# A change to a kernel

A Trainium2 kernel in Tile for eight cores. Each change is traced through the code before it is run; then its result is given, and at the end why.

## The inputs

From the reference program:

~~~python
kernel_name = 'mk_recurrent_d1_jaxref_r8_56355d'
~~~

The reference program's inputs, by name, type and shape, before any split over the cores:

~~~text
L0_attn_x: bfloat16 [4, 1024, 256]
L0_attn_w_q: bfloat16 [256, 256]
L0_attn_w_k: bfloat16 [256, 64]
L0_attn_w_v: bfloat16 [256, 64]
L0_attn_w_o: bfloat16 [256, 256]
L0_attn_attn_norm_w: bfloat16 [256]
L0_attn_moe_norm_w: bfloat16 [256]
L0_attn_gate_w: bfloat16 [256, 8]
L0_attn_w1: bfloat16 [8, 256, 128]
L0_attn_w3: bfloat16 [8, 256, 128]
L0_attn_w2: bfloat16 [8, 128, 256]
L0_ffn_gate_w: bfloat16 [704, 256]
L0_ffn_up_w: bfloat16 [704, 256]
L0_ffn_down_w: bfloat16 [256, 704]
L0_ffn_gate_s: bfloat16 [704]
L0_ffn_up_s: bfloat16 [704]
L0_ffn_down_s: bfloat16 [256]
~~~

## The kernel

This version passes the check below. Lines that stand in the diff are not repeated here, as marked.

~~~python
import numpy as np
import concourse.bass as bass
import concourse.tile as tile
from concourse import mybir
from concourse.masks import make_identity
F32 = mybir.dt.float32
BF = mybir.dt.bfloat16
FP = mybir.dt.float16
FR = mybir.dt.float32r
AF = mybir.ActivationFunctionType
ALU = mybir.AluOpType
AX = mybir.AxisListType
ET = mybir.EngineType
# ... lines 14 to 26 stand in the diff
        c, s = np.cos(ang.astype(np.float64)) * scale, np.sin(ang.astype(np.float64)) * scale
        cc = np.repeat(c, 2, axis=-1)
        ss = np.stack([-s, s], axis=-1).reshape(cc.shape)
# ... lines 30 to 53 stand in the diff
        tc.psum_pool(name="pss", bufs=2) as pss,
# ... lines 55 to 218 stand in the diff
            V.tensor_tensor(q1[:], pq[:].rearrange("p (h f) -> p h f", h=16), qc.unsqueeze(1).to_broadcast([128, 16, 16]), ALU.mult)
            qv = pq[:].rearrange("p (h f t) -> p h f t", h=16, t=2)
# ... lines 221 to 265 stand in the diff
            for b in range(nb):
                last = b == nb - 1
                lo = 64 if last else 0
# ... lines 269 to 282 stand in the diff
                        for r in range(4):
                            PE.matmul(O[lo:128, 4 * g + r, :], pt[:, gg, r * w:(r + 1) * w], Va[:, b, g, :],
                                      start=first, stop=last, skip_group_check=True)
                            first = False
            rz = wk.tile([128, 16], F32, name="rz")
# ... lines 288 to 293 stand in the diff
            aoT = wk.tile([128, 2, 128], FP, name="aoT")
            V.tensor_copy(aoT[:], pat[:])
            po = psm.tile([128, 256], F32, name="po", tag="m")
            for c in range(2):
                PE.matmul(po[:], aoT[:, c], wo[:, c], start=c == 0, stop=c == 1)
            s1 = wk.tile([128, 256], F32, name="s1")
            V.tensor_tensor(s1[:], po[:], xno[:, j], ALU.add)
            sq = wk.tile([128, 256], BF, name="sq")
            ss = wk.tile([128, 1], F32, name="ss")
            S.activation(sq[:], s1[:], AF.Square, accum_out=ss[:])
# ... lines 304 to 317 stand in the diff
            lg = wk.tile([128, 8], F32, name="lg")
            V.tensor_copy(lg[:], pl[:])
            mx = wk.tile([128, 8], F32, name="mx")
            V.max(mx[:], lg[:])
            nb_ = wk.tile([128, 1], F32, name="nb_")
            V.tensor_scalar(nb_[:], mx[:, 0:1], mx[:, 1:2], -0.5, ALU.add, ALU.mult)
            th = wk.tile([128, 8], F32, name="th")
            S.activation(th[:], lg[:], AF.Tanh, bias=nb_[:])
            ge = wk.tile([128, 8], F32, name="ge")
            V.tensor_scalar(ge[:], lg[:], mx[:, 1:2], 0.25, ALU.is_ge, ALU.mult)
            cw = wk.tile([128, 8], BF, name="cw")
            V.scalar_tensor_tensor(cw[:], th[:], 1.0, ge[:], ALU.add, ALU.mult)
            hT = wk.tile([128, 8, 128], BF, name="hT")
            for hh in range(2):
                pg = psm.tile([128, 4, 128], F32, name="pg2", tag="m")
                pu = psm.tile([128, 4, 128], F32, name="pu2", tag="m")
                for e4 in range(4):
# ... lines 335 to 340 stand in the diff
                for e4 in range(4):
                    e = hh * 4 + e4
                    PE.matmul(pc[:, e4], cw[:, e:e + 1].to_broadcast([128, 128]), ident[:], start=True, stop=True)
                sg = wk.tile([128, 4, 128], BF, name="sg2")
                th2 = wk.tile([128, 4, 128], BF, name="th2")
                S.activation(th2[:], pg[:], AF.Tanh, scale=0.5)
                V.scalar_tensor_tensor(sg[:], th2[:], 1.0, pg[:], ALU.add, ALU.mult)
                su = wk.tile([128, 4, 128], BF, name="su2")
                V.tensor_tensor(su[:], pu[:], sg[:], ALU.mult)
                V.tensor_tensor(hT[:, hh * 4:hh * 4 + 4], pc[:], su[:], ALU.mult)
            py = psm.tile([128, 256], F32, name="py2", tag="m")
            for e in range(8):
                PE.matmul(py[:], hT[:, e], w2[:, e], start=e == 0, stop=e == 7)
# ... lines 354 to 367 stand in the diff
~~~

## The check

Each version is built for the chip and then run in the instruction-level simulator with its race detector on. The run must end, and the outputs must be finite and agree with the reference within bounds. A version can fail by a data race, a semaphore race, a deadlock, NaN or inf, wrong values, a read of memory that it has not written, or a refusal by the build. The simulator fills memory that was never written with NaN and refuses most reads of bytes that still belong to an earlier tile. Tile gives a tile its slot at its first write; tiles of one tag take their slots in the order in which the code first writes them, while other ready work may be reordered; a deadlock over slots is found when the kernel is built.

## Change 1, to the kernel above

~~~diff
--- before.py
+++ after.py
@@ -14,13 +14,14 @@
 EPS = 1e-5
 NEG = -30000.0
 def input_shard_spec():
-    return {"L0_attn_x": (("core_a", "core_b"), None, None)}
+    return {}
 def _tables():
     half = 8
     inv = 1.0 / (10000.0 ** (np.arange(half, dtype=np.float64) / half))
     part = np.arange(128)
-    par, i64 = part // 64, part % 64
-    posk = 128 * np.arange(8)[None, :] + (2 * i64 + par)[:, None]
+    a, i64 = part % 2, part // 2
+    par = np.stack([a, 1 - a])
+    posk = 128 * np.arange(8)[None, None, :] + (2 * i64 + par)[:, :, None]
     posq = 256 * np.arange(4)[None, None, :] + 2 * part[None, :, None] + np.arange(2)[:, None, None]
     def cs(pos, scale):
         ang = pos[..., None].astype(np.float32) * inv.astype(np.float32)
@@ -30,24 +31,16 @@
         return cc, ss
     kc, ks = cs(posk, 1.0)
     qc, qs = cs(posq, 0.25)
-    tk = np.concatenate([kc.reshape(128, 128), ks.reshape(128, 128)], 1)
     mrow = -1.5 * np.sqrt(np.log(1.0 + posq))
-    tq = np.concatenate([qc.reshape(2, 128, 64), qs.reshape(2, 128, 64), mrow], 2)
-    iq = np.arange(64)
-    mask = np.zeros((2, 128, 64), np.float32)
-    for p in range(2):
-        mask[p] = np.where((2 * i64 + par)[:, None] > 2 * iq[None, :] + p, NEG, 0.0)
-    return tk.astype(np.float32), tq.astype(np.float32), mask.astype(np.float32)
+    mask = np.where((2 * i64 + par)[:, :, None] > 2 * np.arange(64)[None, None, :] + np.arange(2)[:, None, None], NEG, 0.0)
+    tab = np.concatenate([kc.reshape(2, 128, 128), ks.reshape(2, 128, 128), qc.reshape(2, 128, 64), qs.reshape(2, 128, 64), mrow, mask], 2)
+    return tab.astype(np.float32)
 def kernel(tc, ins, outs):
     nc = tc.nc
     out = outs[0]
     V, S, G, PE = nc.vector, nc.scalar, nc.gpsimd, nc.tensor
-    tk_np, tq_np, mask_np = _tables()
-    tk_d = nc.inline_tensor(tk_np, name="tabk")
-    tq_d = nc.inline_tensor(tq_np, name="tabq")
-    mask_d = nc.inline_tensor(mask_np, name="tabm")
+    tab_d = nc.inline_tensor(_tables(), name="tabs")
     x = ins["L0_attn_x"]
-    xv = x[0].rearrange("(j i p) d -> i j p d", i=128, p=2)
     with (
         tc.sbuf_pool(name="cst", bufs=1) as cst,
         tc.sbuf_pool(name="wk", bufs=2) as wk,
@@ -55,164 +48,145 @@
         tc.psum_pool(name="pso", bufs=1) as pso,
         tc.psum_pool(name="psm", bufs=3) as psm,
     ):
-        xs = cst.tile([128, 4, 2, 256], BF, name="xs")
-        for j in range(4):
-            nc.sync.dma_start(out=xs[:, j], in_=xv[:, j])
         wq = cst.tile([128, 2, 384], BF, name="wq")
-        nc.scalar.dma_start(out=wq[:, :, 0:256], in_=ins["L0_attn_w_q"].rearrange("(c d) n -> d c n", d=128))
-        nc.scalar.dma_start(out=wq[:, :, 256:320], in_=ins["L0_attn_w_k"].rearrange("(c d) n -> d c n", d=128))
-        nc.scalar.dma_start(out=wq[:, :, 320:384], in_=ins["L0_attn_w_v"].rearrange("(c d) n -> d c n", d=128))
-        anB = cst.tile([128, 256], BF, name="anB")
-        nc.scalar.dma_start(out=anB[:], in_=ins["L0_attn_attn_norm_w"][:].partition_broadcast(128))
-        tabk = cst.tile([128, 256], F32, name="tabk_s")
-        nc.scalar.dma_start(out=tabk[:], in_=tk_d[:, :])
-        p_sp = nc.sync.partition_id() % 2
-        tabq = cst.tile([128, 132], F32, name="tabq_s")
-        nc.sync.dma_start(out=tabq[:], in_=tq_d[bass.ds(p_sp, 1), :, :].rearrange("a p f -> (a p) f"))
-        maskf = cst.tile([128, 64], F32, name="maskf")
-        nc.sync.dma_start(out=maskf[:], in_=mask_d[bass.ds(p_sp, 1), :, :].rearrange("a p f -> (a p) f"))
-        xo = cst.tile([128, 4, 256], BF, name="xo")
-        nc.sync.dma_start(out=xo[:], in_=xv[:, :, bass.ds(p_sp, 1), :].rearrange("i j a d -> i j (a d)"))
-        gT = cst.tile([128, 2, 704], BF, name="gT")
-        uT = cst.tile([128, 2, 704], BF, name="uT")
-        dT = cst.tile([128, 6, 256], BF, name="dT")
-        for c in range(2):
-            nc.sync.dma_start_transpose(gT[:, c, :], ins["L0_ffn_gate_w"][:, c * 128:(c + 1) * 128])
-            nc.sync.dma_start_transpose(uT[:, c, :], ins["L0_ffn_up_w"][:, c * 128:(c + 1) * 128])
-        for k in range(6):
-            n = 128 if k < 5 else 64
-            nc.sync.dma_start_transpose(dT[0:n, k, :], ins["L0_ffn_down_w"][:, k * 128:k * 128 + n])
+        S.dma_start(out=wq[:, :, 256:320], in_=ins["L0_attn_w_k"].rearrange("(c d) n -> d c n", d=128))
+        S.dma_start(out=wq[:, :, 320:384], in_=ins["L0_attn_w_v"].rearrange("(c d) n -> d c n", d=128))
+        S.dma_start(out=wq[:, :, 0:256], in_=ins["L0_attn_w_q"].rearrange("(c d) n -> d c n", d=128))
+        nwT = cst.tile([128, 2, 2], BF, name="nwT")
+        S.dma_start(out=nwT[:, 0], in_=ins["L0_attn_attn_norm_w"][:].rearrange("(c d) -> d c", d=128))
+        pid = nc.sync.partition_id()
+        p_sp = pid % 2
+        xb = x[bass.ds(pid // 2, 1), :, :].rearrange("b (j i p) d -> i (b j) p d", i=128, p=2)
+        xs = cst.tile([128, 2, 4, 256], BF, name="xs")
+        tab = cst.tile([128, 452], F32, name="tab_s")
+        for jj in range(2):
+            for a in range(2):
+                nc.sync.dma_start(out=xs[:, a, 2 * jj:2 * jj + 2], in_=xb[:, 2 * jj:2 * jj + 2, bass.ds(p_sp if a == 0 else 1 - p_sp, 1), :].rearrange("i j a d -> i j (a d)"))
+            if jj == 0:
+                nc.sync.dma_start(out=tab[:], in_=tab_d[bass.ds(p_sp, 1), :, :].rearrange("a p f -> (a p) f"))
+        tabk_c = tab[:, 0:128].rearrange("p (b f) -> p b f", b=8)
+        tabk_s = tab[:, 128:256].rearrange("p (b f t) -> p b f t", b=8, t=2)
+        maskf = tab[:, 388:452]
+        gn = cst.tile([128, 2, 6, 256], BF, name="gn")
+        for n, nm in enumerate(("L0_ffn_gate_w", "L0_ffn_up_w")):
+            nc.sync.dma_start(out=gn[:, n, 0:5], in_=ins[nm][0:640, :].rearrange("(k p) d -> p k d", p=128))
+            nc.sync.dma_start(out=gn[:, n, 5], in_=ins[nm][576:704, :])
+        dn = cst.tile([128, 2, 704], BF, name="dn")
+        nc.sync.dma_start(out=dn[:], in_=ins["L0_ffn_down_w"].rearrange("(c p) i -> p c i", p=128))
         sc_b = cst.tile([128, 2, 6], BF, name="sc_b")
-        V.memset(sc_b[:], 0.0)
+        dsT = cst.tile([128, 2], BF, name="dsT")
+        nc.sync.dma_start(out=dsT[:], in_=ins["L0_ffn_down_s"][:].rearrange("(c d) -> d c", d=128))
         for n, nm in enumerate(("L0_ffn_gate_s", "L0_ffn_up_s")):
-            nc.scalar.dma_start(out=sc_b[:, n, 0:5], in_=ins[nm][0:640].rearrange("(k p) -> p k", p=128))
-            nc.scalar.dma_start(out=sc_b[0:64, n, 5:6], in_=ins[nm][640:704].rearrange("(k p) -> p k", p=64))
-        dsB = cst.tile([128, 256], BF, name="dsB")
-        nc.scalar.dma_start(out=dsB[:], in_=ins["L0_ffn_down_s"][:].partition_broadcast(128))
-        mnB = cst.tile([128, 256], BF, name="mnB")
-        nc.scalar.dma_start(out=mnB[:], in_=ins["L0_attn_moe_norm_w"][:].partition_broadcast(128))
+            nc.sync.dma_start(out=sc_b[:, n, 0:5], in_=ins[nm][0:640].rearrange("(k p) -> p k", p=128))
+            nc.sync.dma_start(out=sc_b[:, n, 5:6], in_=ins[nm][576:704].rearrange("(k p) -> p k", p=128))
         wo = cst.tile([128, 2, 256], BF, name="wo")
-        nc.scalar.dma_start(out=wo[:], in_=ins["L0_attn_w_o"].rearrange("(c d) n -> d c n", d=128))
+        nc.sync.dma_start(out=wo[:], in_=ins["L0_attn_w_o"].rearrange("(c d) n -> d c n", d=128))
         gw = cst.tile([128, 2, 8], BF, name="gw")
-        nc.scalar.dma_start(out=gw[:], in_=ins["L0_attn_gate_w"].rearrange("(c d) n -> d c n", d=128))
+        nc.sync.dma_start(out=gw[:], in_=ins["L0_attn_gate_w"].rearrange("(c d) n -> d c n", d=128))
+        nc.sync.dma_start(out=nwT[:, 1], in_=ins["L0_attn_moe_norm_w"][:].rearrange("(c d) -> d c", d=128))
         w1 = cst.tile([128, 2, 8, 128], BF, name="w1")
         w3 = cst.tile([128, 2, 8, 128], BF, name="w3")
         w2 = cst.tile([128, 8, 256], BF, name="w2")
         for c in range(2):
-            nc.scalar.dma_start(out=w1[:, c], in_=ins["L0_attn_w1"][:, c * 128:(c + 1) * 128, :].rearrange("e d i -> d e i"))
-            nc.scalar.dma_start(out=w3[:, c], in_=ins["L0_attn_w3"][:, c * 128:(c + 1) * 128, :].rearrange("e d i -> d e i"))
-        nc.scalar.dma_start(out=w2[:], in_=ins["L0_attn_w2"].rearrange("e i d -> i e d"))
+            nc.sync.dma_start(out=w1[:, c], in_=ins["L0_attn_w1"][:, c * 128:(c + 1) * 128, :].rearrange("e d i -> d e i"))
+            nc.sync.dma_start(out=w3[:, c], in_=ins["L0_attn_w3"][:, c * 128:(c + 1) * 128, :].rearrange("e d i -> d e i"))
+        nc.sync.dma_start(out=w2[:], in_=ins["L0_attn_w2"].rearrange("e i d -> i e d"))
+        epsb = cst.tile([128, 2], F32, name="epsb")
+        V.memset(epsb[:, 0:1], EPS)
+        V.memset(epsb[:, 1:2], EPS * EPS)
+        dum = cst.tile([128, 2], F32, name="dum")
+        S.activation(dum[:, 0:1], epsb[:, 0:1], AF.Sqrt)
+        mhalf = cst.tile([128, 1], F32, name="mhalf")
+        G.memset(mhalf[:], -0.5)
+        identf = cst.tile([128, 128], F32, name="identf")
+        make_identity(nc, identf[:])
+        identh = cst.tile([128, 128], FP, name="identh")
+        V.tensor_copy(identh[:], identf[:])
         ident = cst.tile([128, 128], BF, name="ident")
-        make_identity(nc, ident[:])
-        mhalf = cst.tile([128, 8], F32, name="mhalf")
-        G.memset(mhalf[:], -0.5)
-        Kp = cst.tile([128, 8, 2, 2, 64], FP, name="Kp")
-        G.memset(Kp[:], 0.0)
-        G.memset(Kp[:, :, :, :, 48:49], 1.0)
-        Qp = cst.tile([128, 4, 2, 4, 2, 64], FP, name="Qp")
-        G.memset(Qp[:], 0.0)
+        V.tensor_copy(ident[:], identf[:])
+        Kp = cst.tile([128, 8, 4, 64], FP, name="Kp")
+        V.memset(Kp[:, :, :, 48:64].bitcast(mybir.dt.uint16), 0x3C00)
+        Qp = cst.tile([128, 4, 16, 64], FP, name="Qp")
+        G.memset(Qp[:, :, :, 48:64], 0.0)
         Va = cst.tile([128, 8, 4, 17], FP, name="Va")
         G.memset(Va[:, :, :, 16:17], 1.0)
-        epsb = cst.tile([128, 1], F32, name="epsb")
-        V.memset(epsb[:], EPS)
         wr = cst.tile([128, 2, 384], FR, name="wr")
+        S.copy(wr[:, :, 256:384], wq[:, :, 256:384])
         for c in range(2):
-            G.tensor_copy(wr[:, c], wq[:, c])
-        identf = cst.tile([128, 128], F32, name="identf")
-        make_identity(nc, identf[:])
-        identr = cst.tile([128, 128], FR, name="identr")
-        G.tensor_copy(identr[:], identf[:])
-        identh = cst.tile([128, 128], FP, name="identh")
-        G.tensor_copy(identh[:], identf[:])
-        maskb = cst.tile([128, 64], BF, name="maskb")
-        G.tensor_copy(maskb[:], maskf[:])
-        scf = cst.tile([128, 2, 6], F32, name="scf")
-        G.tensor_copy(scf[:], sc_b[:])
-        sch = cst.tile([128, 6], F32, name="sch")
-        G.tensor_scalar(sch[:], scf[:, 0], 0.5, 0.0, ALU.mult, ALU.add)
-        scp = cst.tile([128, 6], F32, name="scp")
-        G.tensor_tensor(scp[:], sch[:], scf[:, 1], ALU.mult)
-        for k in range(6):
-            n = 128 if k < 5 else 64
-            G.tensor_tensor(dT[0:n, k, :], dT[0:n, k, :], dsB[0:n, :], ALU.mult)
-        xnT = cst.tile([128, 2, 4, 2, 2, 64], FR, name="xnT")
-        xqT = cst.tile([128, 2, 4, 128], FR, name="xqT")
+            for gp in range(2):
+                S.copy(wr[:, c, 128 * gp:128 * gp + 128].rearrange("p (r g f) -> p r g f", r=4, g=2),
+                       wq[:, c, 128 * gp:128 * gp + 128].rearrange("p (g r f) -> p r g f", r=4, g=2))
+        nwf = cst.tile([128, 2, 2], F32, name="nwf")
+        V.tensor_copy(nwf[:, 0], nwT[:, 0])
+        xnT = cst.tile([128, 2, 4, 128, 2], FR, name="xnT")
         xoT = cst.tile([128, 2, 4, 128], FP, name="xoT")
         xno = cst.tile([128, 4, 256], FP, name="xno")
         KT = cst.tile([128, 2, 8, 128], FP, name="KT")
         QT = cst.tile([128, 2, 4, 4, 128], FP, name="QT")
-        p_v = nc.vector.partition_id() % 2
-        for j in range(4):
-            st = wk.tile([128, 2, 6], F32, name="st")
-            mv = wk.tile([128, 2, 2], F32, name="mv")
+        gTu = cst.tile([128, 2, 6, 2, 128], BF, name="gTu")
+        dT = cst.tile([128, 6, 2, 128], BF, name="dT")
+        gff = cst.tile([128, 4, 256], BF, name="gff")
+        hd = cst.tile([128, 6, 512], BF, name="hd")
+        mine = [cst.tile([128, 256], BF, name=f"mine{j}") for j in range(4)]
+        every = [cst.tile([128, 8, 256], BF, name=f"every{j}") for j in range(4)]
+        lnst = {}
+        def stats(jj):
+            st = cst.tile([128, 4, 6], F32, name=f"st{jj}")
+            mv = cst.tile([128, 4, 2], F32, name=f"mv{jj}")
             for a in range(2):
-                V.bn_stats(st[:, a], xs[:, j, a])
-                V.bn_aggr(mv[:, a], st[:, a])
-            sd = wk.tile([128, 2], F32, name="sd")
-            S.activation(sd[:], mv[:, :, 1], AF.Sqrt, bias=epsb[:])
-            rs = wk.tile([128, 2], F32, name="rs")
-            V.reciprocal(rs[:], sd[:])
-            v2 = wk.tile([128, 2], F32, name="v2")
-            V.tensor_tensor(v2[:], mv[:, :, 1], rs[:], ALU.mult)
-            V.tensor_tensor(v2[:], v2[:], rs[:], ALU.mult)
-            sd2 = wk.tile([128, 2], F32, name="sd2")
-            S.activation(sd2[:], v2[:], AF.Sqrt, bias=epsb[:])
-            rr = wk.tile([128, 2], F32, name="rr")
-            V.reciprocal(rr[:], sd2[:])
-            V.tensor_tensor(rr[:], rr[:], rs[:], ALU.mult)
-            h = wk.tile([128, 2, 256], F32, name="h")
+                for u in range(2):
+                    V.bn_stats(st[:, 2 * a + u], xs[:, a, 2 * jj + u])
+                    V.bn_aggr(mv[:, 2 * a + u], st[:, 2 * a + u])
+            sd = cst.tile([128, 6], F32, name=f"sd{jj}")
+            S.activation(sd[:, 0:4], mv[:, :, 1], AF.Sqrt, bias=epsb[:, 1:2], scale=1.0 + EPS)
+            S.activation(sd[:, 4:6], mv[:, 0:2, 1], AF.Sqrt, bias=epsb[:, 0:1])
+            rr = cst.tile([128, 6], F32, name=f"rr{jj}")
+            V.reciprocal(rr[:], sd[:])
+            lnst[jj] = (mv, rr)
+            if jj == 1:
+                S.activation(dum[:, 1:2], sd[:, 0:1], AF.Exp)
+        def prep(j):
+            mv, rr = lnst[j // 2]
+            u = j % 2
             xc = wk.tile([128, 2, 256], F32, name="xc")
             for a in range(2):
-                V.tensor_scalar(xc[:, a], xs[:, j, a], mv[:, a, 0:1], rr[:, a:a + 1], ALU.subtract, ALU.mult)
-                G.tensor_tensor(h[:, a], xc[:, a], anB[:], ALU.mult)
-            rso = wk.tile([128, 2], F32, name="rso")
-            V.tensor_copy(rso[:, 0:1], mv[:, bass.ds(p_v, 1), 0])
-            V.tensor_copy(rso[:, 1:2], rs[:, bass.ds(p_v, 1)])
-            V.tensor_scalar(xno[:, j], xo[:, j], rso[:, 0:1], rso[:, 1:2], ALU.subtract, ALU.mult)
+                (V if a == 0 else G).tensor_scalar(xc[:, a], xs[:, a, j], mv[:, 2 * a + u, 0:1], rr[:, 2 * a + u:2 * a + u + 1], ALU.subtract, ALU.mult)
             for c in range(2):
                 pT = psm.tile([128, 2, 128], F32, name="pT", tag="m")
                 for a in range(2):
-                    PE.transpose(pT[:, a], h[:, a, c * 128:(c + 1) * 128], identf[:])
-                S.copy(xnT[:, c, j], pT[:].rearrange("p a (h i) -> p h a i", h=2))
-            pX = psm.tile([128, 2, 128], FP, name="pX", tag="m")
-            for c in range(2):
-                PE.transpose(pX[:, c], xno[:, j, c * 128:(c + 1) * 128], identh[:])
-            S.copy(xoT[:, :, j], pX[:])
-            V.tensor_copy(xqT[:, :, j, :].rearrange("p c (h i) -> p c h i", h=2),
-                          xnT[:, :, j, :, bass.ds(p_v, 1), :].rearrange("p c h a i -> p c h (a i)"))
+                    PE.transpose(pT[:, a], xc[:, a, c * 128:(c + 1) * 128], identf[:])
+                S.activation(xnT[:, c, j].rearrange("p i a -> p a i"), pT[:], AF.Copy, scale=nwf[:, 0, c:c + 1])
             pk = psm.tile([128, 2, 128], F32, name="pk", tag="m")
             for hh in range(2):
                 for c in range(2):
-                    PE.matmul(pk[:, hh], xnT[:, c, j, hh].rearrange("p a i -> p (a i)"), wr[:, c, 256:384], start=c == 0, stop=c == 1)
+                    PE.matmul(pk[:, hh], xnT[:, c, j, 64 * hh:64 * hh + 64].rearrange("p i a -> p (i a)"), wr[:, c, 256:384], start=c == 0, stop=c == 1)
+            pq = psm.tile([128, 256], F32, name="pq", tag="m")
+            for c in range(2):
+                PE.matmul(pq[:], xnT[:, c, j, :, 0], wr[:, c, 0:256], start=c == 0, stop=c == 1)
             b0 = 2 * j
-            kv = pk[:, :, 0:64].rearrange("p h (g f t) -> p h g f t", g=4, t=2)
-            tc_ = tabk[:, 0:128].rearrange("p (b f) -> p b f", b=8)[:, b0:b0 + 2]
-            ts_ = tabk[:, 128:256].rearrange("p (b f t) -> p b f t", b=8, t=2)[:, b0:b0 + 2]
             k1 = wk.tile([128, 2, 4, 16], F32, name="k1")
             k2 = wk.tile([128, 2, 4, 8, 2], F32, name="k2")
             k3 = wk.tile([128, 2, 4, 16], F32, name="k3")
-            for hh in range(2):
-                V.tensor_tensor(k1[:, hh], pk[:, hh, 0:64].rearrange("p (g f) -> p g f", g=4),
-                                tc_[:, hh].unsqueeze(1).to_broadcast([128, 4, 16]), ALU.mult)
-                for t in range(2):
-                    V.tensor_tensor(k2[:, hh, :, :, t], kv[:, hh, :, :, 1 - t], ts_[:, hh, :, t].unsqueeze(1).to_broadcast([128, 4, 8]), ALU.mult)
+            V.tensor_tensor(k1[:], pk[:, :, 0:64].rearrange("p h (g f) -> p h g f", g=4),
+                            tabk_c[:, b0:b0 + 2].unsqueeze(2).to_broadcast([128, 2, 4, 16]), ALU.mult)
+            kv = pk[:, :, 0:64].rearrange("p h (g f t) -> p h g f t", g=4, t=2)
+            for t in range(2):
+                V.tensor_tensor(k2[:, :, :, :, t], kv[:, :, :, :, 1 - t],
+                                tabk_s[:, b0:b0 + 2, :, t].unsqueeze(2).to_broadcast([128, 2, 4, 8]), ALU.mult)
+            S.copy(Va[:, b0:b0 + 2, :, 0:16], pk[:, :, 64:128].rearrange("p h (g f) -> p h g f", g=4))
             G.tensor_tensor(k3[:], k1[:], k2[:].rearrange("p h g f t -> p h g (f t)"), ALU.add)
-            for hh in range(2):
-                kph = Kp[:, b0 + hh].rearrange("p x y s -> p (x y) s")
-                G.tensor_copy(kph[:, :, 0:16], k3[:, hh])
-                G.tensor_copy(kph[:, :, 32:48], k3[:, hh])
-                G.tensor_tensor(kph[:, :, 16:32], k3[:, hh], kph[:, :, 0:16], ALU.subtract)
-            S.copy(Va[:, b0:b0 + 2, :, 0:16], pk[:, :, 64:128].rearrange("p h (g f) -> p h g f", g=4))
+            kp = Kp[:, b0:b0 + 2].rearrange("p b g s -> p (b g) s")
+            k3v = k3[:].rearrange("p h g f -> p (h g) f")
+            G.tensor_copy(kp[:, :, 0:16], k3v)
+            G.tensor_copy(kp[:, :, 32:48], k3v)
+            G.tensor_tensor(kp[:, :, 16:32], k3v, kp[:, :, 0:16], ALU.subtract)
             pkt = psm.tile([128, 2, 2, 128], FP, name="pkt", tag="m")
             for hh in range(2):
                 for gp in range(2):
-                    PE.transpose(pkt[:, gp, hh], Kp[:, b0 + hh, gp].rearrange("p g s -> p (g s)"), identh[:])
-            V.tensor_copy(KT[:, :, b0:b0 + 2, :], pkt[:])
-            pq = psm.tile([128, 256], F32, name="pq", tag="m")
-            for c in range(2):
-                PE.matmul(pq[:], xqT[:, c, j], wr[:, c, 0:256], start=c == 0, stop=c == 1)
-            qc = tabq[:, 16 * j:16 * j + 16]
-            qs = tabq[:, 64 + 16 * j:64 + 16 * j + 16].rearrange("p (f t) -> p f t", t=2)
+                    PE.transpose(pkt[:, gp, hh], Kp[:, b0 + hh, 2 * gp:2 * gp + 2].rearrange("p g s -> p (g s)"), identh[:])
+            (V.tensor_copy if j > 1 else S.copy)(KT[:, :, b0:b0 + 2, :], pkt[:])
+            qc = tab[:, 256 + 16 * j:272 + 16 * j]
+            qs = tab[:, 320 + 16 * j:336 + 16 * j].rearrange("p (f t) -> p f t", t=2)
             q1 = wk.tile([128, 16, 16], F32, name="q1")
             q2 = wk.tile([128, 16, 8, 2], F32, name="q2")
             q3 = wk.tile([128, 16, 16], F32, name="q3")
@@ -221,45 +195,75 @@
             for t in range(2):
                 V.tensor_tensor(q2[:, :, :, t], qv[:, :, :, 1 - t], qs[:, :, t].unsqueeze(1).to_broadcast([128, 16, 8]), ALU.mult)
             V.tensor_tensor(q3[:], q1[:], q2[:].rearrange("p h f t -> p h (f t)"), ALU.add)
+            qp = Qp[:, j]
+            S.copy(qp[:, :, 0:32].rearrange("p h (u f) -> p h u f", u=2), q3[:].unsqueeze(2).to_broadcast([128, 16, 2, 16]))
             l1 = wk.tile([128, 16], F32, name="l1")
             V.tensor_reduce(l1[:], q3[:], axis=AX.X, op=ALU.add, apply_absolute_value=True)
-            for gp in range(2):
-                qd = Qp[:, j, gp]
-                src = q3[:, 8 * gp:8 * gp + 8].rearrange("p (g r) f -> p r g f", g=2)
-                G.tensor_copy(qd[:, :, :, 0:16], src)
-                G.tensor_copy(qd[:, :, :, 16:32], src)
-                V.tensor_tensor(qd[:, :, :, 32:48], src, qd[:, :, :, 0:16], ALU.subtract)
-                V.tensor_scalar(qd[:, :, :, 48], l1[:, 8 * gp:8 * gp + 8].rearrange("p (g r) -> p r g", g=2), tabq[:, 128 + j:129 + j], None, ALU.mult)
+            V.tensor_scalar(qp[:, :, 48], l1[:], tab[:, 384 + j:385 + j], None, ALU.mult)
+            V.tensor_tensor(qp[:, :, 32:48], q3[:], qp[:, :, 0:16], ALU.subtract)
             pqt = psm.tile([128, 2, 4, 128], FP, name="pqt", tag="m")
             for gp in range(2):
                 for r in range(4):
-                    PE.transpose(pqt[:, gp, r], Qp[:, j, gp, r].rearrange("p g s -> p (g s)"), identh[:])
-            V.tensor_copy(QT[:, :, j], pqt[:])
-        gff = cst.tile([128, 4, 256], BF, name="gff")
-        hd = cst.tile([128, 6, 512], BF, name="hd")
-        for k in range(6):
-            n = 128 if k < 5 else 64
+                    PE.transpose(pqt[:, gp, r], Qp[:, j, 8 * gp + 2 * r:8 * gp + 2 * r + 2].rearrange("p g s -> p (g s)"), identh[:])
+            (V.tensor_copy if j > 1 else S.copy)(QT[:, :, j], pqt[:])
+        def prep_own(j):
+            mv, rr = lnst[j // 2]
+            u = j % 2
+            G.tensor_scalar(xno[:, j], xs[:, 0, j], mv[:, u, 0:1], rr[:, 4 + u:5 + u], ALU.subtract, ALU.mult)
+            pX = psm.tile([128, 2, 128], FP, name="pX", tag="m")
+            for c in range(2):
+                PE.transpose(pX[:, c], xno[:, j, c * 128:(c + 1) * 128], identh[:])
+            S.copy(xoT[:, :, j], pX[:])
+        scf = cst.tile([128, 2, 6], F32, name="scf")
+        sch = cst.tile([128, 6], F32, name="sch")
+        scp = cst.tile([128, 6], F32, name="scp")
+        dsf = cst.tile([128, 2], F32, name="dsf")
+        def ffn_weights():
+            G.tensor_copy(nwf[:, 1], nwT[:, 1])
+            G.tensor_copy(scf[:], sc_b[:])
+            G.tensor_scalar(sch[:], scf[:, 0], 0.5, 0.0, ALU.mult, ALU.add)
+            G.tensor_tensor(scp[:], sch[:], scf[:, 1], ALU.mult)
+            G.memset(scp[0:64, 5:6], 0.0)
+            G.tensor_scalar(dsf[:], dsT[:], 0.5, 0.0, ALU.mult, ALU.add)
+            for c in range(2):
+                G.tensor_scalar(dn[:, c], dn[:, c], dsf[:, c:c + 1], 0.0, ALU.mult, ALU.add)
+            for n in range(2):
+                for k0 in (0, 4):
+                    kn = min(4, 6 - k0)
+                    pw = psm.tile([128, 4, 2, 128], BF, name="pw", tag="m")
+                    for k in range(kn):
+                        for c in range(2):
+                            PE.transpose(pw[:, k, c], gn[:, n, k0 + k, c * 128:(c + 1) * 128], ident[:])
+                    S.copy(gTu[:, n, k0:k0 + kn], pw[:, 0:kn])
+            for k0 in (0, 4):
+                kn = min(4, 6 - k0)
+                pw = psm.tile([128, 4, 2, 128], BF, name="pw", tag="m")
+                for k in range(kn):
+                    i0 = 128 * (k0 + k) if k0 + k < 5 else 576
+                    for c in range(2):
+                        PE.transpose(pw[:, k, c], dn[:, c, i0:i0 + 128], ident[:])
+                S.copy(dT[:, k0:k0 + kn], pw[:, 0:kn])
+        def ffn_hidden(k):
             pg = psm.tile([128, 512], F32, name="pg", tag="m")
             pu = psm.tile([128, 512], F32, name="pu", tag="m")
             for c in range(2):
-                PE.matmul(pg[0:n, :], gT[:, c, k * 128:k * 128 + n], xoT[:, c].rearrange("p j i -> p (j i)"), start=c == 0, stop=c == 1)
-            for c in range(2):
-                PE.matmul(pu[0:n, :], uT[:, c, k * 128:k * 128 + n], xoT[:, c].rearrange("p j i -> p (j i)"), start=c == 0, stop=c == 1)
+                PE.matmul(pg[:], gTu[:, 0, k, c], xoT[:, c].rearrange("p j i -> p (j i)"), start=c == 0, stop=c == 1)
+            for c in range(2):
+                PE.matmul(pu[:], gTu[:, 1, k, c], xoT[:, c].rearrange("p j i -> p (j i)"), start=c == 0, stop=c == 1)
             th = wk.tile([128, 512], BF, name="thf")
-            S.activation(th[0:n, :], pg[0:n, :], AF.Tanh, scale=sch[0:n, k:k + 1])
+            S.activation(th[:], pg[:], AF.Tanh, scale=sch[:, k:k + 1])
             sg = wk.tile([128, 512], BF, name="sg")
-            V.scalar_tensor_tensor(sg[0:n, :], th[0:n, :], 1.0, pg[0:n, :], ALU.add, ALU.mult)
-            V.scalar_tensor_tensor(hd[0:n, k, :], pu[0:n, :], scp[0:n, k:k + 1], sg[0:n, :], ALU.mult, ALU.mult)
-        for j in range(4):
+            V.scalar_tensor_tensor(sg[:], th[:], 1.0, pg[:], ALU.add, ALU.mult)
+            V.scalar_tensor_tensor(hd[:, k, :], pu[:], scp[:, k:k + 1], sg[:], ALU.mult, ALU.mult)
+        def ffn_out(j):
             py = psm.tile([128, 256], F32, name="py", tag="m")
             for k in range(6):
-                n = 128 if k < 5 else 64
-                PE.matmul(py[:], hd[0:n, k, j * 128:(j + 1) * 128], dT[0:n, k, :], start=k == 0, stop=k == 5)
+                PE.matmul(py[:], hd[:, k, j * 128:(j + 1) * 128], dT[:, k].rearrange("p c i -> p (c i)"), start=k == 0, stop=k == 5)
             th = wk.tile([128, 256], BF, name="thg")
-            S.activation(th[:], py[:], AF.Tanh, scale=0.5)
+            S.activation(th[:], py[:], AF.Tanh)
             V.scalar_tensor_tensor(gff[:, j], th[:], 1.0, py[:], ALU.add, ALU.mult)
-        mine = cst.tile([128, 4, 256], BF, name="mine")
-        for j in range(4):
+        Os = {}
+        def attn(j):
             O = pso.tile([128, 16, 17], F32, name="O")
             nb = 2 * j + 2
             first = True
@@ -269,14 +273,14 @@
                 w = 128 - lo
                 for gp in range(2):
                     sp = pss.tile([128, 2, 512], F32, name="sp")
+                    diag = b >= 2 * j
                     for gg in range(2):
-                        g = 2 * gp + gg
-                        diag = b >= 2 * j
                         PE.matmul(sp[:, gg, 0:4 * w], KT[64 * gg:64 * gg + 49, gp, b, :], QT[64 * gg:64 * gg + 49, gp, j, :, lo:128], start=True, stop=not diag)
-                        if diag:
+                    if diag:
+                        for gg in range(2):
                             PE.matmul(sp[:, gg, 0:4 * w].rearrange("p (r q) -> p r q", r=4)[:, :, 0:64], ident[:],
                                       maskb[:].unsqueeze(1).to_broadcast([128, 4, 64]), start=False, stop=True)
-                    pt = wk.tile([128, 2, 512], BF, name="pt", bufs=3)
+                    pt = wk.tile([128, 2, 512], BF, name="pt", bufs=4)
                     S.activation(pt[:, :, 0:4 * w], sp[:, :, 0:4 * w], AF.Exp)
                     for gg in range(2):
                         g = 2 * gp + gg
@@ -288,6 +292,9 @@
             V.reciprocal(rz[:], O[:, :, 16])
             ao = wk.tile([128, 16, 16], FP, name="ao")
             V.tensor_tensor(ao[:], O[:, :, 0:16], rz[:].unsqueeze(2).to_broadcast([128, 16, 16]), ALU.mult)
+            Os[j] = ao
+        def post(j, tail=False):
+            ao = Os[j]
             pat = psm.tile([128, 2, 128], FP, name="pat", tag="m")
             for c in range(2):
                 PE.transpose(pat[:, c], ao[:].rearrange("p h f -> p (h f)")[:, c * 128:(c + 1) * 128], identh[:])
@@ -304,14 +311,15 @@
             ms = wk.tile([128, 1], F32, name="ms")
             G.tensor_scalar(ms[:], ss[:], 1.0 / 256, EPS, ALU.mult, ALU.add)
             rstd = wk.tile([128, 1], F32, name="rstd")
-            G.tensor_tensor(rstd[:], ms[:], mhalf[:, 0:1], ALU.pow)
+            G.tensor_tensor(rstd[:], ms[:], mhalf[:], ALU.pow)
             hm = wk.tile([128, 256], FP, name="hm")
-            V.scalar_tensor_tensor(hm[:], s1[:], rstd[:], mnB[:], ALU.mult, ALU.mult)
+            (V if tail else G).tensor_scalar(hm[:], s1[:], rstd[:], None, ALU.mult)
             pht = psm.tile([128, 2, 128], FP, name="pht", tag="m")
             for c in range(2):
                 PE.transpose(pht[:, c], hm[:, c * 128:(c + 1) * 128], identh[:])
             hmT = wk.tile([128, 2, 128], FP, name="hmT")
-            V.tensor_copy(hmT[:], pht[:])
+            for c in range(2):
+                V.tensor_scalar(hmT[:, c], pht[:, c], nwf[:, 1, c:c + 1], None, ALU.mult)
             pl = psm.tile([128, 8], F32, name="pl", tag="m")
             for c in range(2):
                 PE.matmul(pl[:], hmT[:, c], gw[:, c], start=c == 0, stop=c == 1)
@@ -335,6 +343,8 @@
                     e = hh * 4 + e4
                     for c in range(2):
                         PE.matmul(pg[:, e4], w1[:, c, e], hmT[:, c], start=c == 0, stop=c == 1)
+                for e4 in range(4):
+                    e = hh * 4 + e4
                     for c in range(2):
                         PE.matmul(pu[:, e4], w3[:, c, e], hmT[:, c], start=c == 0, stop=c == 1)
                 pc = psm.tile([128, 4, 128], F32, name="pc2", tag="m")
@@ -354,14 +364,40 @@
             s2 = wk.tile([128, 256], F32, name="s2")
             V.tensor_tensor(s2[:], py[:], s1[:], ALU.add)
             s3 = wk.tile([128, 256], F32, name="s3")
-            V.scalar_tensor_tensor(s3[:], s2[:], 0.5, gff[:, j], ALU.mult, ALU.mult)
-            G.tensor_tensor(mine[:, j], s3[:], xo[:, j], ALU.add)
-        every = cst.tile([128, 8, 1024], BF, name="every")
-        with tc.collective(replica_groups=[list(range(8))], shared_outs=[every[:]], sems=1) as cc:
-            (recv,) = cc.sems
-            inc = cc.remote_dma_broadcast_einops(every[:], mine[:].rearrange("p j d -> p (j d)"), remote_sem=recv, repeat="R p f -> S p R f")
-            cc.wait_inc(recv, inc, acquire=[every[:]])
-        for r in range(8):
-            eng = nc.sync if r % 2 == 0 else nc.scalar
-            eng.dma_start(out=out[r // 2].rearrange("(j i p) d -> i j p d", i=128, p=2)[:, :, r % 2, :],
-                          in_=every[:, r].rearrange("p (j d) -> p j d", j=4))
+            E = V if tail else G
+            E.tensor_tensor(s3[:], s2[:], gff[:, j], ALU.mult)
+            E.tensor_tensor(mine[j][:], s3[:], xs[:, 0, j], ALU.add)
+        def send(j):
+            with tc.collective(replica_groups=[list(range(8))], shared_outs=[every[j][:]], sems=1) as cc:
+                (recv,) = cc.sems
+                inc = cc.remote_dma_broadcast_einops(every[j][:], mine[j][:], remote_sem=recv, repeat="R p f -> S p R f")
+                cc.wait_inc(recv, inc, acquire=[every[j][:]])
+            for b in range(4):
+                nc.sync.dma_start(out=out[b, 256 * j:256 * j + 256, :].rearrange("(i p) d -> i p d", p=2), in_=every[j][:, 2 * b:2 * b + 2])
+        maskb = cst.tile([128, 64], BF, name="maskb")
+        stats(0)
+        G.tensor_copy(maskb[:], maskf)
+        prep(0)
+        prep(1)
+        stats(1)
+        attn(0)
+        prep(2)
+        ffn_weights()
+        attn(1)
+        prep(3)
+        post(0)
+        attn(2)
+        for j in range(4):
+            prep_own(j)
+        for k in range(6):
+            ffn_hidden(k)
+        for j in range(4):
+            ffn_out(j)
+        post(1)
+        attn(3)
+        send(0)
+        send(1)
+        post(2)
+        send(2)
+        post(3, tail=True)
+        send(3)
~~~

### Trace

1. The hunks in order.
 - Shard spec becomes `{}`; the tables merge into one `[2,128,452]` array with a parity-first key order.
 - Loads: `xs` becomes `[128,2,4,256]`, own parity first, picked by `pid // 2` and `pid % 2`. `gn` and `dn` replace the DMA transposes; `nwT`, `dsT` and `sc_b` are loaded as columns.
 - - Constants: `Kp`, `Qp` and `dT` reshaped, `ident` copied from `identf`, `wr` head-permuted, new `nwf` and `gTu`, `gff` and `hd` moved up, and four `mine`/`every` tiles.
 - The body becomes functions: `stats`, `prep`, `prep_own`, `ffn_weights`, `ffn_hidden`, `ffn_out`, `attn`, `post`, `send`. PSUM tag "m" keeps 3 slots.
 - `attn` reorders the mask matmuls, uses `pt` with bufs=4, and stores `Os[j]`.
 - `post` puts the moe norm on `hmT`, splits the `pg`/`pu` loops, and drops the 0.5 from `s3`.
 - One collective becomes four, and a call list ends the kernel.

2. Tables. The widths are 128+128+64+64+4+64 = 452, matching `tab`. The slices start at 0, 128, 256, 320, 384 and 388, which agree. Key partition 2*i64+a has token 2*i64+par, with par = a on even cores and 1-a on odd. Slot a=0 therefore carries the core's own parity, as `bass.ds(p_sp if a == 0 else 1 - p_sp, 1)` loads it. On core 5, `pid // 2` is 2 and parity is 1, and `xb` takes batch 2. The mask compares 2*i64+par with 2*iq+p. This is consistent.

3. Norm algebra. Formerly the factor was rs/sqrt(var*rs²+EPS), that is 1/sqrt(var*(1+EPS)+EPS²). The new `scale=1.0 + EPS` with bias `EPS * EPS` is that value. Columns 4:6 of `rr` hold 1/sqrt(var+EPS) for a=0, u=0,1, and `prep_own` reads `4 + u`. Both agree.

4. Heads. `wr` turns (g r f) into (r g f) within each gp, so head position 8gp+2r+g is what `Qp[:, j, 8 * gp + 2 * r:8 * gp + 2 * r + 2]` takes, giving rows 64g+s. `Kp[..., 48:64]` is bit pattern 0x3C00, fp16 1.0, while `QT` and `KT` use only 49 rows per half. Slots 0:48 are written in `prep` before the transpose. Nothing unwritten is read there.

5. FFN shapes. Chunk 5 holds rows 576..703, so its first 64 rows duplicate chunk 4. `G.memset(scp[0:64, 5:6], 0.0)` zeroes their contribution to `hd`. `dT` chunk 5 uses i0 = 576, matching. Folding 0.5 into `dsf` halves `py`, so `AF.Tanh` without scale and the missing 0.5 in `s3` balance.

6. PSUM. `sp` is 4 KiB with 2 bufs, 4 banks; `O` takes 1; tag "m" 3: 8 in all. `pw` is 4*2*128*2 = 2048 bytes, one bank. In `attn` the two starting matmuls go to different banks (`sp[:, 0]`, `sp[:, 1]`), so the Trainium skill's PSUM page, which has a first matmul clear its whole bank's bits, does no harm to the sibling group. In `prep` the tag order is pT, pT, pk, pq, pkt, pqt: pqt takes pk's slot, whose readers precede it and need nothing from pqt. No cycle of slots.

7. `ao` has two slots. The order is attn(0), attn(1), post(0), attn(2), post(1), attn(3): ao2 takes ao0's slot after post(0) has read it, and ao3 takes ao1's after post(1). That closes.

8. Moved reads: does each have a writer before it in the call list? `maskb` is copied before attn(0). `nwf[:, 0]` is copied among the constants. `nwf[:, 1]` is written in `ffn_weights()`, called before the first `post`. `lnst[1]` comes from stats(1), called before prep(2).
 For post(0) the remaining inputs are `xno[:, 0]` and `gff[:, 0]`. The line in `post` is `V.tensor_tensor(s1[:], po[:], xno[:, j], ALU.add)`. The only printed writer of `xno` is now `G.tensor_scalar(xno[:, j], xs[:, 0, j], ...)` in `prep_own`; the old write in the loop is removed.

9. The call list reads `prep(3)`, `post(0)`, `attn(2)`, then `for j in range(4): prep_own(j)`. Thus post(0) is traced before prep_own(0). At that moment `xno` has no write at all: its tile is `cst.tile(...)` with no memset, and none of the printed lines before the list touches it. The functions emit instructions when called, so defining `prep_own` above `post` does not help.

10. The second such read is in post(0): `E.tensor_tensor(s3[:], s2[:], gff[:, j], ALU.mult)`. The only writer of `gff` is `ffn_out`, called after `attn(2)` and after the hidden chunks. So `gff[:, 0]` also has no earlier writer. post(1) comes after both loops and is sound, as are post(2) and post(3).

11. Could the scheduler repair this by running the later writers first? Dependencies come from access history in program order, so the later `prep_own(0)` write is a write after post(0)'s read and must follow it. The tile also receives its slot only at first write, so the read names bytes the tile does not yet own.

12. Remaining places. `mine[j]` is written in `post(j)` before `send(j)` in each case. The output view `(i p) d` with slots 2b and 2b+1 of `every[j]` gives row 256j+2i+p, right for cores 2b+p. The Trainium skill does not say how the collective's semaphores are reused; no printed line shows a fault. The GpSimd operands, `xc`, `xno`, `hm` and `dn` among them, all lie in SBUF.

13. Weighing: the layout changes hold together, but post(0) reads `xno[:, 0]`, then `gff[:, 0]`, before either is ever written. This is certain on every schedule and is met before any output exists. The NaN that such bytes hold would be only a consequence of the read. The forecast is a failure by a read of memory that was never written.

Verdict before the run: it reads memory that it has not written, or goes out of bounds (chance of passing: 3 in 100).

### Result

The version read memory that it had not written, or went out of bounds.

~~~text
concourse.bass_interp.WorkerFailure: Worker process crashed during simulation: 1 (exit code 1), 2 (exit code 1), 3 (exit code 1), 4 (exit code 1), 5 (exit code 1), 6 (exit code 1), 7 (exit code 1), 8 (exit code 1)
Worker 1 raised RuntimeError: Attempt to read data for sbuf tensor xno_183 (id: 32) accessed memory that's uninitialized
(The other workers' errors are in this exception's `raised`, and on stderr.)
~~~

## Trying a fix

Step 9 found this fault: worker 1's `xno_183` (id 32) is the `xno` tile whose column 0 `post(0)` reads before `prep_own(0)` writes it. The repair moves the own-token and FFN loops ahead of `post(0)`, which also supplies step 10's `gff[:, 0]`.

~~~diff
--- before.py
+++ after.py
@@ -386,6 +386,4 @@
         attn(1)
         prep(3)
-        post(0)
-        attn(2)
         for j in range(4):
             prep_own(j)
@@ -394,4 +392,6 @@
         for j in range(4):
             ffn_out(j)
+        post(0)
+        attn(2)
         post(1)
         attn(3)
~~~

Both inputs of `post(0)` now have earlier writers; the loops need only `stats` and `ffn_weights`, which are called before them. `post(0)` still precedes `attn(2)`, so the two `ao` slots are freed in order, and no tile is added. Tag "m" keeps three slots with no new cycle. What remains is a fault the crash hid, in the numbers or the four collectives; a pass is likely. Chance of passing: 86 in 100.

The patched version passed the check.

The run confirms that the moved loops close both early reads, with matching outputs; the patched version was not run on a chip. The patch cures the fault. It gives up the issue order in which `post(0)` and `attn(2)` stood ahead of the own-token and FFN loops. By the code, `ffn_out(1)` to `ffn_out(3)` could follow `attn(2)`, since `post(0)` reads only `gff[:, 0]`; no run tested that.

## Why change 1 failed

The rule is that a read like those of `xno` and `gff` in `post(0)` needs an earlier write in the order in which the calls emit instructions; it comes from the code together with the message. Before the change, the loops that wrote `xno` and `gff` stood ahead of the attention loop that read them.

On a chip `post(0)` would add whatever bytes SBUF held and multiply by more of them, giving wrong rows for `mine[0]` (not run).

The trace in hindsight. The forecast was right, and steps 9 and 10 decided it. The first run stopped at the read of step 9; the read of step 10 stands in the code too, and the patched version has neither, since there `post(0)` follows both loops.

Recounted and holding: the 452 columns, the norm factor, `pw` at 2048 bytes, 8 PSUM banks.

Step 6 says "the tag order is pT, pT, pk, pq, pkt, pqt: pqt takes pk's slot"; with 3 slots that come free in the order in which their tiles were first written, the sixth tile takes the third's, so in that case it is right for the first call. `prep` has six tiles and `ffn_weights` also six, so in that case it repeats in the later calls.

The doubt in step 12 about collective semaphores is settled for the checker by the pass of the patched version, which sends all four.

To carry over. When straight-line loops are turned into functions and their calls interleaved, list for each call the part of every persistent tile that it reads, and check that a write of that part stands earlier, in the call itself or in the code and calls before it.
